# Placement of the first half's residual add and output in the last expert pair on the Vector engine

A Trainium2 kernel in raw Bass, reviewed for correctness before it was run.

## The reference

~~~python
import numpy as np
import jax
import jax.numpy as jnp
def _softmax(x, axis=-1):
    return jax.nn.softmax(x, axis=axis)
def _gelu(x):
    return jax.nn.gelu(x, approximate=True)
def _silu(x):
    return jax.nn.silu(x)
def _sigmoid(x):
    return jax.nn.sigmoid(x)
def _layernorm(x, axis=-1, eps=1e-05):
    m = jnp.mean(x, axis=axis, keepdims=True)
    v = jnp.var(x, axis=axis, keepdims=True)
    return (x - m) / jnp.sqrt(v + eps)
def _scatter_add(tgt, idx, src, axis=0):
    return tgt.at[idx].add(src)
def _segment_sum(src, seg, n):
    return jax.ops.segment_sum(src, seg, n)
kernel_name = 'mk_adaln_ffn_d1_seqx_r8_f2ea4c'
def setup_inputs(seed: int=0):
    np.random.seed(seed)
    _w = jnp.asarray
    def _rec_inputs():
        import jax
        import jax.numpy as jnp
        _rk = jax.random.key(seed)
        x = -7.109e-05 + 0.9999 * jax.random.normal(jax.random.fold_in(_rk, 1), (32, 32, 256), jnp.float32)
        _lenS = 32 - jax.random.randint(jax.random.fold_in(_rk, 7), (32,), 0, max(1, 32 // 4) + 1, jnp.int32)
        _lenS2 = 32 - jax.random.randint(jax.random.fold_in(_rk, 8), (32,), 0, max(1, 32 // 4) + 1, jnp.int32)
        itok_B_0_6 = jax.random.randint(jax.random.fold_in(_rk, 11), (32,), 0, 7, jnp.int32)
        return (x, itok_B_0_6)
    x, itok_B_0_6 = _rec_inputs()
    def _L0_cond_setup():
        import jax, jax.numpy as jnp
        import numpy as np
        B, T, D_IN, D_OUT = (16, 256, 256, 256)
        N_ADAPTERS, RANK = (8, 16)
        key = jax.random.key(seed)
        k_x, k_w, k_a, k_b, k_s, k_idx = jax.random.split(key, 6)
        x = jax.random.normal(k_x, (B, T, D_IN), dtype=jnp.float32)
        W = jax.random.normal(k_w, (D_OUT, D_IN), dtype=jnp.float32) * (1.0 / np.sqrt(D_IN))
        A = jax.random.normal(k_a, (N_ADAPTERS, RANK, D_IN), dtype=jnp.float32) * 0.02
        Bm = jax.random.normal(k_b, (N_ADAPTERS, D_OUT, RANK), dtype=jnp.float32) * 0.02
        scalings = jnp.ones((N_ADAPTERS,), dtype=jnp.float32)
        adapter_idx = jax.random.randint(k_idx, (B,), 0, N_ADAPTERS, dtype=jnp.int32)
        return {'x': x, 'W': W, 'A': A, 'Bm': Bm, 'scalings': scalings, 'adapter_idx': adapter_idx}
    _L0_cond_all = _L0_cond_setup()
    _L0_cond_in = {k: v for k, v in _L0_cond_all.items() if k in ('W', 'A', 'Bm', 'scalings')}
    del _L0_cond_all
    def _L0_ffn_setup():
        import jax, jax.numpy as jnp
        import numpy as np
        _Q_IN = 128
        _LUT_MIN = -128
        _Q_OUT = 1 << 16
        _TOP_K = 2
        _EXP_LUT = (jnp.exp(jnp.arange(_LUT_MIN, 1, dtype=jnp.float32) / _Q_IN) * _Q_OUT).astype(jnp.int32)
        def softmax_integer(logits):
            li = jnp.round(logits.astype(jnp.float32) * _Q_IN).astype(jnp.int32)
            shifted = jnp.clip(li - li.max(axis=-1, keepdims=True), _LUT_MIN, None)
            exp_vals = _EXP_LUT[shifted - _LUT_MIN]
            exp_sum = jnp.clip(exp_vals.sum(axis=-1, keepdims=True), 1, None)
            return exp_vals.astype(jnp.float32) / exp_sum.astype(jnp.float32)
        key = jax.random.key(seed)
        k0, k1, k2, k3, k4 = jax.random.split(key, 5)
        B, S, H, I, E = (4, 256, 256, 704, 8)
        x = jax.random.normal(k0, (B, S, H), dtype=jnp.float32)
        w_gate = jax.random.normal(k1, (E, H), dtype=jnp.float32) * 0.02
        w1 = jax.random.normal(k2, (E, I, H), dtype=jnp.float32) * 0.02
        w2 = jax.random.normal(k3, (E, H, I), dtype=jnp.float32) * 0.02
        w3 = jax.random.normal(k4, (E, I, H), dtype=jnp.float32) * 0.02
        return {'x': x, 'w_gate': w_gate, 'w1': w1, 'w2': w2, 'w3': w3}
    _L0_ffn_all = _L0_ffn_setup()
    _L0_ffn_in = {k: v for k, v in _L0_ffn_all.items() if k in ('w_gate', 'w1', 'w2', 'w3')}
    del _L0_ffn_all
    return {'x': x, 'itok_B_0_6': itok_B_0_6, 'L0_cond_W': _L0_cond_in['W'], 'L0_cond_A': _L0_cond_in['A'], 'L0_cond_Bm': _L0_cond_in['Bm'], 'L0_cond_scalings': _L0_cond_in['scalings'], 'L0_ffn_w_gate': _L0_ffn_in['w_gate'], 'L0_ffn_w1': _L0_ffn_in['w1'], 'L0_ffn_w2': _L0_ffn_in['w2'], 'L0_ffn_w3': _L0_ffn_in['w3']}
def reference(x, itok_B_0_6, L0_cond_W, L0_cond_A, L0_cond_Bm, L0_cond_scalings, L0_ffn_w_gate, L0_ffn_w1, L0_ffn_w2, L0_ffn_w3):
    import jax
    import jax.numpy as jnp
    def _L0_cond_ref(x, W, A, Bm, scalings, adapter_idx):
        import jax, jax.numpy as jnp
        import numpy as np
        B, T, D_IN, D_OUT = (16, 256, 256, 256)
        N_ADAPTERS, RANK = (8, 16)
        H = jnp.einsum('btd,od->bto', x, W)
        A_b = A[adapter_idx]
        B_b = Bm[adapter_idx]
        s_b = scalings[adapter_idx]
        xa = jnp.einsum('btd,brd->btr', x, A_b)
        delta = jnp.einsum('btr,bor->bto', xa, B_b)
        delta = jax.lax.stop_gradient(delta * s_b[:, None, None])
        return H + delta
    def _L0_ffn_ref(x, w_gate, w1, w2, w3):
        import jax, jax.numpy as jnp
        import numpy as np
        _Q_IN = 128
        _LUT_MIN = -128
        _Q_OUT = 1 << 16
        _TOP_K = 2
        _EXP_LUT = (jnp.exp(jnp.arange(_LUT_MIN, 1, dtype=jnp.float32) / _Q_IN) * _Q_OUT).astype(jnp.int32)
        def softmax_integer(logits):
            li = jnp.round(logits.astype(jnp.float32) * _Q_IN).astype(jnp.int32)
            shifted = jnp.clip(li - li.max(axis=-1, keepdims=True), _LUT_MIN, None)
            exp_vals = _EXP_LUT[shifted - _LUT_MIN]
            exp_sum = jnp.clip(exp_vals.sum(axis=-1, keepdims=True), 1, None)
            return exp_vals.astype(jnp.float32) / exp_sum.astype(jnp.float32)
        orig_shape = x.shape
        H = orig_shape[-1]
        xf = x.reshape(-1, H)
        T = xf.shape[0]
        E = w_gate.shape[0]
        router_logits = xf @ w_gate.T
        routing_weights = softmax_integer(router_logits)
        top_w, top_i = jax.lax.top_k(routing_weights, _TOP_K)
        top_w = top_w / top_w.sum(axis=-1, keepdims=True)
        combine = jnp.zeros((T, E), xf.dtype).at[jnp.arange(T)[:, None], top_i].add(top_w)
        out = jnp.zeros_like(xf)
        for e in range(E):
            h = jax.nn.silu(xf @ w1[e].T) * (xf @ w3[e].T)
            out = out + combine[:, e:e + 1] * (h @ w2[e].T)
        return out.reshape(orig_shape)
    x = x + _L0_ffn_ref(_L0_cond_ref(x, L0_cond_W, L0_cond_A, L0_cond_Bm, L0_cond_scalings, itok_B_0_6), L0_ffn_w_gate, L0_ffn_w1, L0_ffn_w2, L0_ffn_w3)
    return x
_drawn_inputs = setup_inputs
def setup_inputs(seed=0):
    import zlib
    import numpy as np
    out = dict(_drawn_inputs(seed))
    spreads = {'L0_cond_scalings': (1.0, 0.6)}
    factors = {'L0_cond_A': 8.0, 'L0_cond_Bm': 8.0}
    for name, (base, spread) in spreads.items():
        noise = np.random.default_rng([zlib.crc32(name.encode()), seed]).standard_normal(out[name].shape)
        drawn = base * np.exp(spread * noise) if base else spread * noise
        out[name] = jnp.asarray(drawn.astype(out[name].dtype))
    for name, factor in factors.items():
        out[name] = (out[name] * factor).astype(out[name].dtype)
    return out
~~~

## The kernel before

This version passed the check below.

~~~python
from contextlib import ExitStack
import concourse.bass as bass
from concourse import mybir
P = 128
TOKENS = 1024
DIM = 256
KC = DIM // P
HALF = 512
HALVES = TOKENS // HALF
BATCH, SEQ = 32, 32
ADAPTERS, RANK = 8, 16
EXPERTS = 8
HIDDEN = 704
FULL = HIDDEN // P
TAIL = HIDDEN - FULL * P
TILES = TOKENS // P
PAIRS = EXPERTS // 2
ITEM_COLS = 2 * KC * P
TAILS_AT = FULL * ITEM_COLS
DOWN_AT = TAILS_AT + KC * 2 * TAIL
W_COLS = DOWN_AT + FULL * DIM
FIRST_ITEMS = 2
PIECES = [slice(0, FIRST_ITEMS * ITEM_COLS), slice(FIRST_ITEMS * ITEM_COLS, DOWN_AT), slice(DOWN_AT, W_COLS)]
PK_A = 0
PK_W = PK_A + KC * P
PK_B = PK_W + KC * DIM
PK_G = PK_B + DIM
PK_S = PK_G + KC * EXPERTS
PK_COLS = PK_S + 1
UNITS = 4
PER_UNIT = FULL + 1
ITEMS = UNITS * PER_UNIT
FULLS = UNITS * FULL
DOWNS = ITEMS - 2
LAST_ITEM = [(2 + h) * PER_UNIT + PER_UNIT - 1 for h in range(2)]
RESIDUAL_AFTER = ITEMS - 4
LAG = 4
AHEAD = 2
RING = 6
HIDS = 4
WARM_UP = 11
Q_IN = 128.0
LUT_MIN = -128.0
EXP_POLY = [1.2659316303564871e-11, 9.735014572243017e-09, 6.169693278934574e-06,
            0.0031588352285325527, 1.2130615711212158, 310.5437927246094, 39749.59375]
KEY_OFFSET = 8.0 * (1 - LUT_MIN / 2)
ROUND_SIGNED = 1.5 * 2.0 ** 23
ROUND_POSITIVE = 2.0 ** 23
ALU = mybir.AluOpType
ACT = mybir.ActivationFunctionType
F32 = mybir.dt.float32
F32R = mybir.dt.float32r
I32 = mybir.dt.int32
AX_X = mybir.AxisListType.X
def unit_of(n):
    return n // (2 * PER_UNIT), (n // PER_UNIT) % 2, n % PER_UNIT
def has_down(n):
    par, _, j = unit_of(n)
    return par == 1 or j < FULL
def next_ahead(n, last_pair):
    if not last_pair or n + AHEAD < ITEMS - 1:
        return n + AHEAD
    return ITEMS - 1 if n == ITEMS - 2 else None
def fulls_through(n):
    return sum(unit_of(m)[2] < FULL for m in range(n + 1))
def downs_through(n):
    return sum(has_down(m) for m in range(n + 1))
def moe_kernel(nc, x_dram, pack_dram, idx_dram, w_dram, wtail_dram, comb_dram, out_dram):
    with ExitStack() as ctx:
        def sb(name, shape, dt=F32):
            return ctx.enter_context(nc.sbuf_tensor(name, shape, dt))
        def ps(name, shape):
            return ctx.enter_context(nc.psum_tensor(name, shape, F32))
        def sem(name):
            return ctx.enter_context(nc.semaphore(name))
        x = sb("x", [P, KC, TOKENS])
        idx = sb("idx", [P, BATCH], I32)
        idx_f = sb("idx_f", [P, BATCH])
        adapter_i = sb("adapter_i", [P, 1], I32)
        adapter_f = sb("adapter_f", [P, 1])
        adapter_mask = sb("adapter_mask", [P, BATCH])
        c_hi = sb("c_hi", [P, KC, TOKENS], F32R)
        c_lo = sb("c_lo", [P, KC, TOKENS], F32R)
        ident = sb("ident", [P, P])
        zeros = sb("zeros", [P, P], F32R)
        tie = sb("tie", [P, TILES * EXPERTS])
        rt = sb("rt", [P, 7, TILES * EXPERTS])
        rs = sb("rs", [P, 6, TILES])
        comb_et = sb("comb_et", [P, EXPERTS, TILES])
        combT = sb("combT", [EXPERTS * TILES, P])
        w_raw = [sb(f"w_raw{i}", [P, W_COLS]) for i in range(2)]
        w_hi = [sb(f"w_hi{i}", [P, W_COLS], F32R) for i in range(2)]
        w_lo = [sb(f"w_lo{i}", [P, W_COLS], F32R) for i in range(2)]
        wt_raw = sb("wt_raw", [P, DIM])
        wt_hi = sb("wt_hi", [P, DIM], F32R)
        wt_lo = sb("wt_lo", [P, DIM], F32R)
        sg = [sb(f"sg{i}", [P, HALF]) for i in range(2)]
        hid = [sb(f"hid{i}", [P, HALF]) for i in range(HIDS)]
        hidc = [sb(f"hidc{i}", [P, HALF]) for i in range(2)]
        h_hi = [sb(f"h_hi{i}", [P, HALF], F32R) for i in range(RING)]
        h_lo = [sb(f"h_lo{i}", [P, HALF], F32R) for i in range(RING)]
        t_hi = [sb(f"t_hi{i}", [P, HALF], F32R) for i in range(HALVES)]
        t_lo = [sb(f"t_lo{i}", [P, HALF], F32R) for i in range(HALVES)]
        with ExitStack() as early:
            def sb_early(name, shape, dt=F32):
                return early.enter_context(nc.sbuf_tensor(name, shape, dt))
            x_hi = sb_early("x_hi", [P, KC, TOKENS], F32R)
            x_lo = sb_early("x_lo", [P, KC, TOKENS], F32R)
            pack = sb_early("pack", [P, PK_COLS])
            pk_hi = sb_early("pk_hi", [P, PK_G], F32R)
            pk_lo = sb_early("pk_lo", [P, PK_G], F32R)
            g_both = sb_early("g_both", [P, KC, 2, EXPERTS], F32R)
        router_w = pack[:, PK_G:PK_S].rearrange("p (c e) -> p c e", e=EXPERTS)
        comb = sb("comb", [P, EXPERTS * TOKENS])
        xa, xa_hi, xa_lo = hid[0:HALVES], h_hi[0:HALVES], h_lo[0:HALVES]
        out_sb = [[comb[:, (KC * h + oc) * HALF:(KC * h + oc + 1) * HALF] for oc in range(KC)]
                  for h in range(HALVES)]
        acc = ps("acc", [P, HALVES, KC, HALF])
        gate_ps = [ps(f"gate_ps{i}", [P, HALF]) for i in range(2)]
        up_ps = [ps(f"up_ps{i}", [P, HALF]) for i in range(2)]
        x_in = [sem(f"x_in{i}") for i in range(3)]
        pack_a_in = sem("pack_a_in")
        pack_in = sem("pack_in")
        idx_in = sem("idx_in")
        w_first_in = sem("w_first_in")
        w_in = [sem(f"w_in{i}") for i in range(2)]
        wt_in = sem("wt_in")
        consts_ready = sem("consts_ready")
        zeros_ready = sem("zeros_ready")
        pool_step = sem("pool_step")
        pk_hi_ready = sem("pk_hi_ready")
        pk_lo_ready = sem("pk_lo_ready")
        g_hi_ready = sem("g_hi_ready")
        g_lo_ready = sem("g_lo_ready")
        x_hi_ready = sem("x_hi_ready")
        x_lo_ready = sem("x_lo_ready")
        xa_done = sem("xa_done")
        xa_masked = sem("xa_masked")
        xa_hi_ready = sem("xa_hi_ready")
        xa_lo_ready = sem("xa_lo_ready")
        cond_done = sem("cond_done")
        c_hi_ready = sem("c_hi_ready")
        c_lo_ready = sem("c_lo_ready")
        logits_done = sem("logits_done")
        logits_read = sem("logits_read")
        dve_step = sem("dve_step")
        combine_ready = sem("combine_ready")
        spread_done = sem("spread_done")
        spread_copied = sem("spread_copied")
        combT_done = sem("combT_done")
        combT_copied = sem("combT_copied")
        combT_stored = sem("combT_stored")
        comb_first_in = sem("comb_first_in")
        comb_rest_in = sem("comb_rest_in")
        w_hi_first = sem("w_hi_first")
        w_split = sem("w_split")
        wt_split = sem("wt_split")
        whi_step = sem("whi_step")
        gates_done = sem("gates_done")
        ups_done = sem("ups_done")
        silu_done = sem("silu_done")
        hid_done = sem("hid_done")
        hidc_done = sem("hidc_done")
        h_hi_ready = sem("h_hi_ready")
        h_lo_ready = sem("h_lo_ready")
        downs_done = sem("downs_done")
        last_oc_done = sem("last_oc_done")
        out_ready = sem("out_ready")
        out_stored = sem("out_stored")
        def tok_of(h):
            return slice(h * HALF, (h + 1) * HALF)
        def as_f32(ap):
            return ap.bitcast(F32)
        def item_buffers(n, hi, lo):
            par, half, j = unit_of(n)
            if j < FULL:
                return hi[n % RING][:, :], lo[n % RING][:, :], slice(0, P)
            rows = slice(par * TAIL, par * TAIL + TAIL)
            return t_hi[half][rows, :], t_lo[half][rows, :], rows
        block = ctx.enter_context(nc.Block())
        @block.sync
        def _(sp):
            for kc in range(KC):
                sp.dma_start(x[:, kc, 0:HALF], x_dram[:, kc, 0:HALF]).then_inc(x_in[kc], 16)
            sp.dma_start(x[:, :, HALF:], x_dram[:, :, HALF:]).then_inc(x_in[2], 16)
            first, others = PIECES[0], slice(PIECES[0].stop, W_COLS)
            sp.dma_start(w_raw[0][:, first], w_dram[0, :, first]).then_inc(w_first_in, 16)
            sp.dma_start(w_raw[0][:, others], w_dram[0, :, others]).then_inc(w_in[0], 16)
            sp.dma_start(w_raw[1][:, :], w_dram[1, :, :]).then_inc(w_in[1], 16)
            sp.dma_start(wt_raw[:, :], wtail_dram[0, :, :]).then_inc(wt_in, 16)
            sp.wait_ge(combT_copied, 1)
            sp.dma_start(comb_dram.rearrange("e (t k) -> (e t) k", k=P), combT[:, :]).then_inc(combT_stored, 16)
            sp.wait_ge(combT_stored, 16)
            flat = comb_dram.rearrange("(a e) t -> a (e t)", a=1)
            sp.dma_start(comb[:, HALF:TOKENS],
                         flat[:, HALF:TOKENS].broadcast_to([P, TOKENS - HALF])).then_inc(comb_first_in, 16)
            sp.dma_start(comb[:, TOKENS:],
                         flat[:, TOKENS:].broadcast_to([P, (EXPERTS - 1) * TOKENS])).then_inc(comb_rest_in, 16)
            with sp.Fori(1, PAIRS) as p:
                for par in range(2):
                    sp.wait_ge(w_split, len(PIECES) * (2 * (p - 1) + par + 1))
                    sp.dma_start(w_raw[par][:, :], w_dram[bass.ds(2 * p + par, 1), :, :]
                                 .rearrange("a p c -> p (a c)")).then_inc(w_in[par], 16)
                sp.wait_ge(wt_split, p)
                sp.dma_start(wt_raw[:, :], wtail_dram[bass.ds(p, 1), :, :]
                             .rearrange("a p c -> p (a c)")).then_inc(wt_in, 16)
            for h in range(HALVES):
                for oc in range(KC):
                    sp.wait_ge(out_ready, KC * h + oc + 1)
                    sp.dma_start(out_dram[:, oc, h * HALF:(h + 1) * HALF],
                                 out_sb[h][oc]).then_inc(out_stored, 16)
            sp.wait_ge(out_stored, 16 * HALVES * KC)
        @block.gpsimd
        def _(pool):
            nc.gpsimd.memset(as_f32(zeros[:, :]), 0.0).then_inc(zeros_ready, 1)
            nc.gpsimd.memset(ident[:, :], 0.0).then_inc(pool_step, 1)
            nc.gpsimd.iota(adapter_i[:, :], [[0, 1]], base=0, channel_multiplier=1).then_inc(pool_step, 1)
            for e in range(EXPERTS):
                nc.gpsimd.memset(tie[:, :].rearrange("p (t e) -> p t e", e=EXPERTS)[:, :, e:e + 1],
                                 KEY_OFFSET + EXPERTS - 1 - e)
            pool.wait_ge(pool_step, 2)
            nc.gpsimd.affine_select(out=ident[:, :], in_=ident[:, :], compare_op=ALU.not_equal, fill=1.0, base=0,
                                    pattern=[[-1, P]], channel_multiplier=1).then_inc(consts_ready, 1)
            def lo_part(raw, hi, lo, done):
                nc.gpsimd.tensor_tensor(lo, raw, as_f32(hi), ALU.subtract).then_inc(done, 1)
            steps = 0
            for e in range(EXPERTS):
                par, p = e % 2, e // 2
                pool.wait_ge(w_in[par], 16 * (p + 1)) if e > 0 else None
                if p > 0:
                    pool.wait_ge(downs_done, DOWNS * (p - 1) + downs_through(2 * (par + 1) * PER_UNIT - 1))
                for k, cols in enumerate(PIECES):
                    raw, hi, lo = w_raw[par][:, cols], w_hi[par][:, cols], w_lo[par][:, cols]
                    if e == 0:
                        pool.wait_ge(w_hi_first, k + 1)
                    else:
                        steps += 1
                        nc.gpsimd.tensor_copy(hi, raw).then_inc(whi_step, 1)
                        pool.wait_ge(whi_step, steps)
                    lo_part(raw, hi, lo, w_split)
                if par == 1:
                    steps += 1
                    pool.wait_ge(wt_in, 16 * (p + 1))
                    nc.gpsimd.tensor_copy(wt_hi[:, :], wt_raw[:, :]).then_inc(whi_step, 1)
                    pool.wait_ge(whi_step, steps)
                    lo_part(wt_raw[:, :], wt_hi[:, :], wt_lo[:, :], wt_split)
        @block.scalar
        def _(act):
            act.dma_start(pack[:, 0:PK_W], pack_dram[:, 0:PK_W]).then_inc(pack_a_in, 16)
            act.dma_start(pack[:, PK_W:], pack_dram[:, PK_W:]).then_inc(pack_in, 16)
            act.dma_start(idx[:, :], idx_dram[:, :]).then_inc(idx_in, 16)
            nc.scalar.preload_act_table(ACT.Silu)
            def copy(out, in_):
                return nc.scalar.activation(out, in_, ACT.Copy)
            def xa_hi_part(h):
                act.wait_ge(xa_masked, h + 1)
                copy(xa_hi[h][:, :], xa[h][:, :]).then_inc(xa_hi_ready, 1)
            def c_hi_part(h):
                for oc in range(KC):
                    act.wait_ge(cond_done, KC * h + oc + 1)
                    copy(c_hi[:, oc, tok_of(h)], acc[:, h, oc, :]).then_inc(c_hi_ready, 1)
            def w_hi_part(k):
                act.wait_ge(w_first_in if k == 0 else w_in[0], 16)
                copy(w_hi[0][:, PIECES[k]], w_raw[0][:, PIECES[k]]).then_inc(w_hi_first, 1)
            act.wait_ge(pack_a_in, 16)
            copy(pk_hi[:, 0:PK_W], pack[:, 0:PK_W]).then_inc(pk_hi_ready, 1)
            for kc in range(KC):
                act.wait_ge(x_in[kc], 16)
                copy(x_hi[:, kc, 0:HALF], x[:, kc, 0:HALF]).then_inc(x_hi_ready, 1)
            act.wait_ge(pack_in, 16)
            copy(pk_hi[:, PK_W:], pack[:, PK_W:PK_G]).then_inc(pk_hi_ready, 1)
            copy(g_both[:, :, 0, :], router_w).then_inc(g_hi_ready, 1)
            act.wait_ge(x_in[2], 16)
            copy(x_hi[:, :, HALF:], x[:, :, HALF:]).then_inc(x_hi_ready, 1)
            xa_hi_part(0)
            w_hi_part(0)
            c_hi_part(0)
            xa_hi_part(1)
            w_hi_part(1)
            c_hi_part(1)
            w_hi_part(2)
            def silu(n, p):
                _, _, j = unit_of(n)
                _, _, rows = item_buffers(n, h_hi, h_lo)
                src = gate_ps[n % 2][:, :] if j < FULL else gate_ps[n % 2][0:TAIL, :]
                act.wait_ge(gates_done, ITEMS * p + n + 1)
                nc.scalar.activation(sg[n % 2][rows, :], src, ACT.Silu).then_inc(silu_done, 1)
            for n in range(AHEAD):
                silu(n, 0)
            act.wait_ge(spread_done, 1)
            copy(comb[:, 0:HALF], acc[:, 1, 0, :]).then_inc(spread_copied, 1)
            act.wait_ge(combT_done, 1)
            copy(combT[:, :], acc[0:EXPERTS * TILES, 1, 1, 0:P]).then_inc(combT_copied, 1)
            def pair(p, last_pair):
                for n in range(ITEMS):
                    hi, _, rows = item_buffers(n, h_hi, h_lo)
                    act.wait_ge(hidc_done, ITEMS * p + n + 1)
                    copy(hi, hidc[n % 2][rows, :]).then_inc(h_hi_ready, 1)
                    ahead = next_ahead(n, last_pair)
                    if ahead is not None:
                        silu(ahead % ITEMS, p + ahead // ITEMS)
            with act.Fori(0, PAIRS - 1) as p:
                pair(p, False)
            pair(PAIRS - 1, True)
        @block.vector
        def _(dve):
            steps = [0]
            def chain(ins):
                steps[0] += 1
                ins.then_inc(dve_step, 1)
                dve.wait_ge(dve_step, steps[0])
            def pk_lo_part(cols, count):
                dve.wait_ge(pk_hi_ready, count)
                nc.vector.tensor_tensor(pk_lo[:, cols], pack[:, cols], as_f32(pk_hi[:, cols]),
                                        ALU.subtract).then_inc(pk_lo_ready, 1)
            def x_lo_part(kc, tok, count):
                dve.wait_ge(x_hi_ready, count)
                nc.vector.tensor_tensor(x_lo[:, kc, tok], x[:, kc, tok], as_f32(x_hi[:, kc, tok]),
                                        ALU.subtract).then_inc(x_lo_ready, 1)
            nb = HALF // SEQ
            def mask_part(h):
                dve.wait_ge(xa_done, h + 1)
                nc.vector.tensor_tensor(
                    xa[h][:, :].rearrange("p (b s) -> p b s", s=SEQ),
                    gate_ps[h][:, :].rearrange("p (b s) -> p b s", s=SEQ),
                    adapter_mask[:, h * nb:(h + 1) * nb].unsqueeze(2).broadcast_to([P, nb, SEQ]),
                    ALU.mult).then_inc(xa_masked, 1)
                dve.wait_ge(xa_hi_ready, h + 1)
                nc.vector.tensor_tensor(xa_lo[h][:, :], xa[h][:, :], as_f32(xa_hi[h][:, :]),
                                        ALU.subtract).then_inc(xa_lo_ready, 1)
            def c_lo_part(h):
                for oc in range(KC):
                    dve.wait_ge(c_hi_ready, KC * h + oc + 1)
                    nc.vector.tensor_tensor(c_lo[:, oc, tok_of(h)], acc[:, h, oc, :],
                                            as_f32(c_hi[:, oc, tok_of(h)]), ALU.subtract).then_inc(c_lo_ready, 1)
            pk_lo_part(slice(0, PK_W), 1)
            for kc in range(KC):
                x_lo_part(kc, slice(0, HALF), kc + 1)
            pk_lo_part(slice(PK_W, PK_G), 2)
            dve.wait_ge(g_hi_ready, 1)
            nc.vector.tensor_tensor(g_both[:, :, 1, :], router_w, as_f32(g_both[:, :, 0, :]),
                                    ALU.subtract).then_inc(g_lo_ready, 1)
            dve.wait_ge(consts_ready, 1)
            chain(nc.vector.tensor_scalar(adapter_i[:, :], adapter_i[:, :], 4, None, ALU.arith_shift_right))
            nc.vector.tensor_copy(adapter_f[:, :], adapter_i[:, :]).then_inc(dve_step, 1)
            steps[0] += 1
            dve.wait_ge(idx_in, 16)
            chain(nc.vector.tensor_copy(idx_f[:, :], idx[:, :]))
            dve.wait_ge(pack_in, 16)
            chain(nc.vector.tensor_scalar(adapter_mask[:, :], idx_f[:, :], adapter_f[:, :],
                                          pack[:, PK_S:PK_S + 1], ALU.is_equal, ALU.mult))
            mask_part(0)
            x_lo_part(slice(0, KC), slice(HALF, TOKENS), KC + 1)
            c_lo_part(0)
            mask_part(1)
            c_lo_part(1)
            def hidden(n, p):
                _, _, j = unit_of(n)
                _, _, rows = item_buffers(n, h_hi, h_lo)
                up = up_ps[n % 2][:, :] if j < FULL else gate_ps[n % 2][TAIL:2 * TAIL, :]
                if j < FULL:
                    dve.wait_ge(ups_done, FULLS * p + fulls_through(n))
                dve.wait_ge(silu_done, ITEMS * p + n + 1)
                nc.vector.tensor_tensor(hid[n % HIDS][rows, :], up, sg[n % 2][rows, :],
                                        ALU.mult).then_inc(hid_done, 1)
            def full(i):
                return rt[:, i, :]
            def by_tile(i):
                return rt[:, i, :].rearrange("p (t e) -> p t e", e=EXPERTS)
            def spread(i):
                return rs[:, i, :].unsqueeze(2).broadcast_to([P, TILES, EXPERTS])
            def beside(ins):
                steps[0] += 1
                ins.then_inc(dve_step, 1)
            z, poly, key, key2, picked, top = range(6)
            most, total, inv_total, key_1, key_2, top_total = range(6)
            logit_parts = up_ps[1][:, 0:2 * TILES * EXPERTS].rearrange("p (t s e) -> p t e s", s=2, e=EXPERTS)
            dve.wait_ge(logits_done, 1)
            nc.vector.tensor_reduce(by_tile(z), logit_parts, AX_X, ALU.add).then_inc(logits_read, 1)
            dve.wait_ge(logits_read, 1)
            chain(nc.vector.tensor_scalar(full(z), full(z), Q_IN, ROUND_SIGNED, ALU.mult, ALU.add))
            chain(nc.vector.tensor_reduce(rs[:, most, :], by_tile(z), AX_X, ALU.max))
            chain(nc.vector.tensor_tensor(by_tile(z), by_tile(z), spread(most), ALU.subtract))
            chain(nc.vector.tensor_scalar(full(z), full(z), LUT_MIN, -LUT_MIN / 2, ALU.max, ALU.add))
            hidden(0, 0)
            beside(nc.vector.tensor_scalar(full(poly), full(z), EXP_POLY[0], None, ALU.mult))
            chain(nc.vector.scalar_tensor_tensor(full(key), full(z), float(EXPERTS), tie[:, :], ALU.mult, ALU.add))
            selection = [
                lambda: nc.vector.tensor_reduce(rs[:, key_1, :], by_tile(key), AX_X, ALU.max),
                lambda: nc.vector.tensor_tensor(by_tile(key2), by_tile(key), spread(key_1), ALU.is_lt),
                lambda: nc.vector.tensor_tensor(full(key2), full(key2), full(key), ALU.mult),
                lambda: nc.vector.tensor_reduce(rs[:, key_2, :], by_tile(key2), AX_X, ALU.max),
                lambda: nc.vector.tensor_tensor(by_tile(picked), by_tile(key), spread(key_2), ALU.is_ge),
            ]
            for c, select in zip(EXP_POLY[1:-1], selection, strict=True):
                beside(nc.vector.scalar_tensor_tensor(full(poly), full(poly), c, full(z), ALU.add, ALU.mult))
                chain(select())
            chain(nc.vector.tensor_scalar(full(poly), full(poly), EXP_POLY[-1], -0.5, ALU.add, ALU.add))
            chain(nc.vector.tensor_scalar(full(poly), full(poly), ROUND_POSITIVE, ROUND_POSITIVE,
                                          ALU.add, ALU.subtract))
            beside(nc.vector.tensor_reduce(rs[:, total, :], by_tile(poly), AX_X, ALU.add))
            chain(nc.vector.tensor_tensor(full(top), full(poly), full(picked), ALU.mult))
            chain(nc.vector.tensor_scalar(rs[:, total, :], rs[:, total, :], 1.0, None, ALU.max))
            chain(nc.vector.reciprocal(rs[:, inv_total, :], rs[:, total, :]))
            chain(nc.vector.tensor_tensor(by_tile(top), by_tile(top), spread(inv_total), ALU.mult))
            chain(nc.vector.tensor_reduce(rs[:, top_total, :], by_tile(top), AX_X, ALU.add))
            chain(nc.vector.reciprocal(rs[:, most, :], rs[:, top_total, :]))
            nc.vector.tensor_tensor(comb_et[:, :, :].rearrange("p e t -> p t e"), by_tile(top), spread(most),
                                    ALU.mult).then_inc(combine_ready, 1)
            hidden(1, 0)
            def combined(n, p, last_pair):
                par, half, j = unit_of(n)
                _, lo, rows = item_buffers(n, h_hi, h_lo)
                if n == 0:
                    dve.wait_ge(spread_copied, 1)
                if n == PER_UNIT:
                    dve.wait_ge(comb_first_in, 16)
                if n == 2 * PER_UNIT:
                    dve.wait_ge(comb_rest_in, 16)
                dve.wait_ge(hid_done, ITEMS * p + n + 1)
                if n >= 2:
                    dve.wait_ge(h_lo_ready, ITEMS * p + n - 1)
                at = (2 * p + par) * TOKENS + half * HALF
                nc.vector.tensor_tensor(hidc[n % 2][rows, :], hid[n % HIDS][rows, :], comb[rows, bass.ds(at, HALF)],
                                        ALU.mult).then_inc(hidc_done, 1)
                ahead = next_ahead(n, last_pair)
                if ahead == n + AHEAD:
                    hidden(ahead % ITEMS, p + ahead // ITEMS)
                dve.wait_ge(h_hi_ready, ITEMS * p + n + 1)
                nc.vector.tensor_tensor(lo, hidc[n % 2][rows, :], as_f32(hi_of(n)), ALU.subtract).then_inc(h_lo_ready, 1)
                if ahead == n + 1:
                    hidden(ahead, p)
            def hi_of(n):
                return item_buffers(n, h_hi, h_lo)[0]
            with dve.Fori(0, PAIRS - 1) as p:
                for n in range(ITEMS):
                    combined(n, p, False)
                dve.wait_ge(h_lo_ready, ITEMS * p + ITEMS)
            def residual(h):
                for oc in range(KC):
                    if oc == 0:
                        dve.wait_ge(last_oc_done, h + 1)
                    else:
                        dve.wait_ge(downs_done, DOWNS * (PAIRS - 1) + downs_through(LAST_ITEM[h]))
                    nc.vector.tensor_tensor(out_sb[h][oc], acc[:, h, oc, :], x[:, oc, tok_of(h)],
                                            ALU.add).then_inc(out_ready, 1)
            for n in range(ITEMS):
                combined(n, PAIRS - 1, True)
                if n == RESIDUAL_AFTER:
                    residual(0)
            residual(1)
        @block.tensor
        def _(pe):
            def product(out, terms, start, stop):
                passes = [q for whi, wlo, vhi, vlo in terms for q in ((wlo, vhi), (whi, vlo), (whi, vhi))]
                for i, (w, v) in enumerate(passes):
                    last = nc.tensor.matmul(out, w, v, start=start and i == 0, stop=stop and i == len(passes) - 1)
                return last
            def small(at, width, kc_step, kc):
                cols = slice(at + kc * kc_step, at + kc * kc_step + width)
                return pk_hi[:, cols], pk_lo[:, cols]
            wide_zeros = zeros[:, :].unsqueeze(1).broadcast_to([P, HALF // P, P])
            pe.wait_ge(zeros_ready, 1)
            for _ in range(WARM_UP):
                nc.tensor.matmul(up_ps[0][:, :], zeros[:, :], wide_zeros, start=True, stop=True)
            def adapters(h):
                tok = tok_of(h)
                for kc in range(KC):
                    w_h, w_l = small(PK_A, P, P, kc)
                    pe.wait_ge(x_hi_ready, kc + 1 if h == 0 else KC + 1)
                    if h == kc == 0:
                        pe.wait_ge(pk_hi_ready, 1)
                    nc.tensor.matmul(gate_ps[h][:, :], w_h, x_hi[:, kc, tok], start=kc == 0, stop=False)
                    if h == kc == 0:
                        pe.wait_ge(pk_lo_ready, 1)
                    nc.tensor.matmul(gate_ps[h][:, :], w_l, x_hi[:, kc, tok], start=False, stop=False)
                for kc in range(KC):
                    pe.wait_ge(x_lo_ready, kc + 1 if h == 0 else KC + 1)
                    last = nc.tensor.matmul(gate_ps[h][:, :], small(PK_A, P, P, kc)[0], x_lo[:, kc, tok],
                                            start=False, stop=kc == KC - 1)
                last.then_inc(xa_done, 1)
            def base(h):
                pe.wait_ge(pk_lo_ready, 2)
                for oc in range(KC):
                    product(acc[:, h, oc, :],
                            [(*small(PK_W + oc * P, P, DIM, kc), x_hi[:, kc, tok_of(h)], x_lo[:, kc, tok_of(h)])
                             for kc in range(KC)], True, False)
            def low_rank(h):
                pe.wait_ge(xa_lo_ready, h + 1)
                for oc in range(KC):
                    product(acc[:, h, oc, :],
                            [(*small(PK_B + oc * P, P, 0, 0), xa_hi[h][:, :], xa_lo[h][:, :])],
                            False, True).then_inc(cond_done, 1)
            def logits(h):
                pe.wait_ge(g_lo_ready, 1)
                pe.wait_ge(c_lo_ready, KC * (h + 1))
                for t in range(h * TILES // HALVES, (h + 1) * TILES // HALVES):
                    tok = slice(t * P, (t + 1) * P)
                    at = 2 * EXPERTS * t
                    both = up_ps[1][:, at:at + 2 * EXPERTS]
                    for kc in range(KC):
                        nc.tensor.matmul(both, c_hi[:, kc, tok], g_both[:, kc, :, :].rearrange("p s e -> p (s e)"),
                                         start=kc == 0, stop=False, skip_group_check=True)
                    for kc in range(KC):
                        last = nc.tensor.matmul(both[:, 0:EXPERTS], c_lo[:, kc, tok], g_both[:, kc, 0, :],
                                                start=False, stop=kc == KC - 1, skip_group_check=True)
                last.then_inc(logits_done, 1) if h == HALVES - 1 else None
            def gate_up(n, p, before_up=None):
                par, half, j = unit_of(n)
                if j == 0 and half == 0:
                    pe.wait_ge(w_split, len(PIECES) * (2 * p + par) + 1)
                if j == FIRST_ITEMS and half == 0:
                    pe.wait_ge(w_split, len(PIECES) * (2 * p + par) + 2)
                def cols(at):
                    return [(w_hi[par][:, at + kc * P:at + kc * P + P], w_lo[par][:, at + kc * P:at + kc * P + P],
                             c_hi[:, kc, tok_of(half)], c_lo[:, kc, tok_of(half)]) for kc in range(KC)]
                if j < FULL:
                    product(gate_ps[n % 2][:, :], cols(j * ITEM_COLS), True, True).then_inc(gates_done, 1)
                    if before_up:
                        before_up()
                    product(up_ps[n % 2][:, :], cols(j * ITEM_COLS + KC * P), True, True).then_inc(ups_done, 1)
                else:
                    product(gate_ps[n % 2][:, :], cols(TAILS_AT), True, True).then_inc(gates_done, 1)
            def down(n, p, last_pair):
                par, half, j = unit_of(n)
                if not has_down(n):
                    return
                pe.wait_ge(h_lo_ready, ITEMS * p + n + 1)
                if j < FULL:
                    if j == 0 and half == 0:
                        pe.wait_ge(w_split, len(PIECES) * (2 * p + par + 1))
                    at, whi, wlo, hhi, hlo = DOWN_AT + j * DIM, w_hi[par], w_lo[par], h_hi[n % RING], h_lo[n % RING]
                else:
                    if half == 0:
                        pe.wait_ge(wt_split, p + 1)
                    at, whi, wlo, hhi, hlo = 0, wt_hi, wt_lo, t_hi[half], t_lo[half]
                final = last_pair and par == 1 and j == FULL
                for oc in range(KC):
                    cols = slice(at + oc * P, at + oc * P + P)
                    last = product(acc[:, half, oc, :], [(whi[:, cols], wlo[:, cols], hhi[:, :], hlo[:, :])],
                                   False, final)
                    if final and oc == 0:
                        last.then_inc(last_oc_done, 1)
                last.then_inc(downs_done, 1)
            def clear(h):
                for oc in range(KC):
                    nc.tensor.matmul(acc[:, h, oc, :], zeros[:, :], wide_zeros, start=True, stop=False)
            adapters(0)
            base(0)
            low_rank(0)
            adapters(1)
            base(1)
            logits(0)
            low_rank(1)
            gate_up(0, 0)
            logits(1)
            gate_up(1, 0, lambda: pe.wait_ge(logits_read, 1))
            clear(0)
            pe.wait_ge(hid_done, 1)
            gate_up(2, 0)
            pe.wait_ge(consts_ready, 1)
            pe.wait_ge(combine_ready, 1)
            for t in range(TILES // HALVES):
                last = nc.tensor.matmul(acc[:, 1, 0, t * P:(t + 1) * P], comb_et[:, 0, t:t + 1].broadcast_to([P, P]),
                                        ident[:, :], start=True, stop=True)
            last.then_inc(spread_done, 1)
            nc.tensor.matmul(acc[0:EXPERTS * TILES, 1, 1, 0:P], comb_et[:, :, :].rearrange("p e t -> p (e t)"),
                             ident[:, :], start=True, stop=True).then_inc(combT_done, 1)
            pe.wait_ge(hid_done, 2)
            gate_up(3, 0)
            pe.wait_ge(spread_copied, 1)
            pe.wait_ge(combT_copied, 1)
            clear(1)
            def pair(p, last_pair):
                for n in range(ITEMS):
                    ahead = n + LAG
                    if ahead < ITEMS or not last_pair:
                        q = p if ahead < ITEMS else p + 1
                        pe.wait_ge(hid_done, ITEMS * p + ahead - 1)
                        gate_up(ahead % ITEMS, q)
                    down(n, p, last_pair)
            with pe.Fori(0, PAIRS - 1) as p:
                pair(p, False)
            pair(PAIRS - 1, True)
def kernel(**inputs):
    import numpy as np
    import concourse.bacc as bacc
    from concourse.bass_utils import run_bass_kernel_spmd
    def chunked(a):
        return a.reshape(KC, P, *a.shape[1:]).swapaxes(0, 1)
    x = np.asarray(inputs["x"]).reshape(TOKENS, DIM)
    scal = np.repeat(np.asarray(inputs["L0_cond_scalings"]), RANK).reshape(P, 1)
    pack = np.concatenate([
        chunked(np.asarray(inputs["L0_cond_A"]).reshape(ADAPTERS * RANK, DIM).T).reshape(P, KC * P),
        chunked(np.asarray(inputs["L0_cond_W"]).T).reshape(P, KC * DIM),
        np.asarray(inputs["L0_cond_Bm"]).transpose(0, 2, 1).reshape(ADAPTERS * RANK, DIM),
        chunked(np.asarray(inputs["L0_ffn_w_gate"]).T).reshape(P, KC * EXPERTS),
        scal], axis=1)
    w1, w2, w3 = (np.asarray(inputs[f"L0_ffn_w{i}"]) for i in (1, 2, 3))
    body = FULL * P
    gate, up = w1.transpose(0, 2, 1), w3.transpose(0, 2, 1)
    full = np.stack([gate[:, :, :body], up[:, :, :body]])
    full = full.reshape(2, EXPERTS, KC, P, FULL, P).transpose(1, 3, 4, 0, 2, 5).reshape(EXPERTS, P, TAILS_AT)
    tails = np.concatenate([gate[:, :, body:], up[:, :, body:]], axis=2)
    tails = tails.reshape(EXPERTS, KC, P, 2 * TAIL).transpose(0, 2, 1, 3).reshape(EXPERTS, P, KC * 2 * TAIL)
    dn = w2.transpose(0, 2, 1)
    dn_full = dn[:, :body].reshape(EXPERTS, FULL, P, DIM).transpose(0, 2, 1, 3).reshape(EXPERTS, P, FULL * DIM)
    arrays = {
        "x_t": chunked(x.T),
        "small_weights": pack,
        "adapter_of_batch": np.broadcast_to(np.asarray(inputs["itok_B_0_6"]), (P, BATCH)),
        "expert_weights": np.concatenate([full, tails, dn_full], axis=2),
        "tail_down_weights": dn[:, body:].reshape(PAIRS, P, DIM),
    }
    arrays = {k: np.ascontiguousarray(v) for k, v in arrays.items()}
    nc = bacc.Bacc("TRN2", target_bir_lowering=False, num_devices=1)
    args = [nc.dram_tensor(k, v.shape, mybir.dt.from_np(v.dtype), kind="ExternalInput").ap()
            for k, v in arrays.items()]
    comb_dram = nc.dram_tensor("combine_t", (EXPERTS, TOKENS), F32, kind="Internal").ap()
    out = nc.dram_tensor("out_t", (P, KC, TOKENS), F32, kind="ExternalOutput").ap()
    moe_kernel(nc, *args, comb_dram, out)
    got = run_bass_kernel_spmd(nc, [arrays], core_ids=[0]).results[0]["out_t"]
    return got.transpose(1, 0, 2).reshape(DIM, TOKENS).T.reshape(BATCH, SEQ, DIM)
~~~

## The change

The final step adds `x` to the accumulated expert output, one 512-token half and one 128-channel chunk at a time, and hands each block to the store queue. The first half's two adds used to run back to back after item 20 of the last pair. They now run one each inside items 22 and 23, between the combine multiply and the wait for ScalarE's rounded copy, so that the Vector engine does useful work while it would otherwise wait. The second half's adds still close the kernel.

~~~diff
--- before.py
+++ after.py
@@ -32,9 +32,8 @@
 ITEMS = UNITS * PER_UNIT
 FULLS = UNITS * FULL
 DOWNS = ITEMS - 2
 LAST_ITEM = [(2 + h) * PER_UNIT + PER_UNIT - 1 for h in range(2)]
-RESIDUAL_AFTER = ITEMS - 4
 LAG = 4
 AHEAD = 2
 RING = 6
 HIDS = 4
@@ -407,8 +406,15 @@
             chain(nc.vector.reciprocal(rs[:, most, :], rs[:, top_total, :]))
             nc.vector.tensor_tensor(comb_et[:, :, :].rearrange("p e t -> p t e"), by_tile(top), spread(most),
                                     ALU.mult).then_inc(combine_ready, 1)
             hidden(1, 0)
+            def residual(h, oc):
+                if oc == 0:
+                    dve.wait_ge(last_oc_done, h + 1)
+                else:
+                    dve.wait_ge(downs_done, DOWNS * (PAIRS - 1) + downs_through(LAST_ITEM[h]))
+                nc.vector.tensor_tensor(out_sb[h][oc], acc[:, h, oc, :], x[:, oc, tok_of(h)],
+                                        ALU.add).then_inc(out_ready, 1)
             def combined(n, p, last_pair):
                 par, half, j = unit_of(n)
                 _, lo, rows = item_buffers(n, h_hi, h_lo)
                 if n == 0:
@@ -425,8 +431,10 @@
                                         ALU.mult).then_inc(hidc_done, 1)
                 ahead = next_ahead(n, last_pair)
                 if ahead == n + AHEAD:
                     hidden(ahead % ITEMS, p + ahead // ITEMS)
+                if last_pair and n >= ITEMS - KC:
+                    residual(0, n - (ITEMS - KC))
                 dve.wait_ge(h_hi_ready, ITEMS * p + n + 1)
                 nc.vector.tensor_tensor(lo, hidc[n % 2][rows, :], as_f32(hi_of(n)), ALU.subtract).then_inc(h_lo_ready, 1)
                 if ahead == n + 1:
                     hidden(ahead, p)
@@ -435,21 +443,12 @@
             with dve.Fori(0, PAIRS - 1) as p:
                 for n in range(ITEMS):
                     combined(n, p, False)
                 dve.wait_ge(h_lo_ready, ITEMS * p + ITEMS)
-            def residual(h):
-                for oc in range(KC):
-                    if oc == 0:
-                        dve.wait_ge(last_oc_done, h + 1)
-                    else:
-                        dve.wait_ge(downs_done, DOWNS * (PAIRS - 1) + downs_through(LAST_ITEM[h]))
-                    nc.vector.tensor_tensor(out_sb[h][oc], acc[:, h, oc, :], x[:, oc, tok_of(h)],
-                                            ALU.add).then_inc(out_ready, 1)
             for n in range(ITEMS):
                 combined(n, PAIRS - 1, True)
-                if n == RESIDUAL_AFTER:
-                    residual(0)
-            residual(1)
+            for oc in range(KC):
+                residual(1, oc)
         @block.tensor
         def _(pe):
             def product(out, terms, start, stop):
                 passes = [q for whi, wlo, vhi, vlo in terms for q in ((wlo, vhi), (whi, vlo), (whi, vhi))]
~~~

## The check

The check is the build for the chip, then a run in the instruction-level simulator with its race detector on. The run must end, and the outputs must be finite and agree with the reference within bounds. The ways it can end:

A. it passes
B. a data race: two accesses to the same memory (SBUF, PSUM or DRAM) that nothing orders, a PSUM bank conflict among them
C. a semaphore race: a wait that different increments can meet, or an increment or clear that is not ordered with a wait and can change what the wait sees
D. deadlock or hang: instructions wait on each other for ever, whether the build finds the cycle, the simulator stops, or the run times out
E. NaN or inf turns up in an output or on the way
F. wrong values: finite, but they differ from the reference by more than the check allows
G. a read of memory that was never written or still holds another tile's data, or an access out of bounds
H. the build refuses the kernel: no space, an operand or instruction that the hardware rules do not allow, or a check of the builder such as low-precision accumulation
I. the chip stops the program with an error

## The review, before the run

Constants: `PER_UNIT` = 6, `ITEMS` = 24, `KC` = 2, `DOWNS` = 22, `LAST_ITEM` = [17, 23]. The new condition `last_pair and n >= ITEMS - KC` fires at n = 22 with oc 0 and at n = 23 with oc 1. The looped pairs pass `False`, so the loop body is unchanged. `RESIDUAL_AFTER` has no remaining use. `residual` is defined before `combined`, and its names are all in scope.

**Deadlock, the first risk, since two waits now sit in the middle of an item.**
- At n = 22, DVE waits `last_oc_done` >= 1, which PE raises in `down(17)`. PE reaches it after `gate_up(21)`, which needs hid_done 24p+20, so items through 19. `down(17)` itself needs h_lo_ready 24p+18.
- DVE has issued all of these by combined(19). `hidden(22)`, run in combined(20), already waited for the up product of item 22. PE issues that product after `down(17)`.
- At n = 23 the wait is downs_done >= 66 + downs_through(17) = 66 + 16 = 82, met by the same `down(17)`.
- `down(17)` also needs wt_split 4, from GpSimd. It does not depend on items 22 or 23.
- ACT needs hidc_done 24p+23 for item 22, and that multiply precedes the residual. `silu(23)` follows that copy, and `hidden(23)` follows the subtraction. No cycle exists.

**Order lost by moving the old waits, the place that deserves the least trust.** The residual waits formerly told DVE before items 21–23 that `down(17)` was complete.
- `h_lo[n % RING]` at n = 21 reuses item 15's slot, and n = 22 reuses item 16's slot. Both need downs only through 16.
- ups_done for item 22, waited on in `hidden(22)`, already proves `down(17)` by PE program order.
- ACT's `h_hi` copies inherit this through hidc_done.
- Item 23 uses `t_hi[1]`/`t_lo[1]`, last read by PE in the previous pair.

**PSUM.** `acc` is 8 KiB per partition, one bank per (half, oc).
- The residual reads `acc[:, 0, 0]` and `acc[:, 0, 1]`. After `down(17)` PE writes only `acc[:, 1, …]`, since items 18–23 are half 1.
- Reading oc 0 while PE writes oc 1 touches another bank.
- The groups are closed: `final` is true at item 17. ACT and PE use `gate_ps`/`up_ps` in other banks.

**Output buffers.** `out_sb[0]` is `comb[:, 0:1024]`, expert 0's weights. Items 22 and 23 read expert 7 at columns from 7680.
- Expert 0's last reads were in pair 0. Their completion reached DVE through hidc_done, ACT and h_hi_ready.
- The DMA writers were waited on with comb_first_in and comb_rest_in.
- `out_sb[1]` covers columns 1024–2047 and does not overlap a store in flight from half 0.

**Semaphores.**
- `out_ready` still gets four increments from DVE in the order (0,0), (0,1), (1,0), (1,1), and SP waits for 1 to 4 in that order.
- `last_oc_done` cannot reach 2 before h_lo(23), so the wait for 1 is unambiguous. residual(1, 0) waits for 2 and residual(1, 1) for 66 + 22 = 88.
- The counts for hid_done, hidc_done and h_lo_ready do not change.

**DVE's own hazards.**
- hidc[n % 2] is kept until the subtraction. The residual writes neither hidc nor hid.
- Read-after-write on hidc still goes through `dve.wait_ge(h_hi_ready, ITEMS * p + n + 1)`.
- `hid[3]` for item 23 was last read at item 19, long complete.
- `sg[1]` for `silu(23)` is ordered after `hidden(21)` by hidc_done.

**Operands and numerics.** The residual takes one PSUM and one SBUF input, both fp32 from partition 0 and [128, 512]. The VectorE page of the Trainium skill ties the cross-quadrant hang to two SBUF tensor inputs in different quadrants, and no instruction here has that. The arithmetic is the same.

Every suspicion closes on an existing wait.

A 95%, B 2%, C 0.5%, D 1.5%, E 0.2%, F 0.4%, G 0.2%, H 0.1%, I 0.1%.
Forecast: A.

## The result

The version passed the check.

## Which parts matter

Each of these was run through the same check:

- the change without its part at lines 36 to 36 (from `RESIDUAL_AFTER = ITEMS - 4`) of the kernel before: passed the check

## Why

The version passed, and the run that left the line `RESIDUAL_AFTER = ITEMS - 4` in place passed too. With the other hunks in place nothing reads that name, so removing it or leaving it changes no instruction. That run therefore says nothing about the moved waits. What follows is worked out from the code, and the passing run agrees with it.

**The waits inside items 22 and 23.**
- `next_ahead(20, True)` is 22, so DVE ran `hidden(22)` during item 20 of the last pair.
- Item 22 has j = 4, so `hidden(22)` waited for `ups_done` >= `FULLS * p + fulls_through(n)` = 60 + 20 = 80.
- PE raises the 80th increment in `gate_up(22)`, at its own n = 18. `down(17)`, at n = 17, stands before it in the PE stream.
- The TensorE page of the Trainium skill says that matmuls complete in program order. By the time the multiply of `hidden(22)` starts, `last_oc_done` is therefore at least 1 and `downs_done` at least 66 + 16 = 82.
- Both new waits of the first half are thus already met when DVE reaches them.

**What would have closed a cycle (none of these was run).**
- The same code at item 17 would put the `last_oc_done` wait before that item's `h_lo_ready` increment. `down(17)` waits for exactly that increment, 72 + 18 = 90, so DVE and PE would wait for each other.
- Without `last_pair` in `if last_pair and n >= ITEMS - KC:`, the first loop trip would wait for `last_oc_done`. Only the last pair raises it, because `final = last_pair and par == 1 and j == FULL`. PE could not get past `down(22)`, which needs the `h_lo` that DVE has yet to write.
- Moving `residual(1, oc)` ahead of the subtraction of item 23 would wait for `last_oc_done` >= 2 or `downs_done` >= 88. Both come from `down(23)`, which needs that subtraction.

**Order that the old place gave to items 21 to 23.** Before the change, the residual waits stood after item 20 and told DVE that `down(17)` was finished. Items 21 and 22 rewrite ring slots 3 and 4, last read by `down(15)` and `down(16)`. The `ups_done` wait of 80 in item 20 covers both. ScalarE's `h_hi` copies get the same order from `hidc_done`, which DVE raises after that wait.

**PSUM.** `acc` takes four banks, and the four gate and up tensors take the other four. The residual of half 0 reads `acc[:, 0, oc, :]`. After `down(17)` PE writes only `acc[:, 1, …]` and the `gate_ps`/`up_ps` banks, since items 18 to 23 are half 1.

**Output buffer.** `out_sb[0]` is columns 0 to 1023 of `comb`. Items 22 and 23 read columns 7680 to 8191. The ScalarE and DMA writers of these columns were waited on in pair 0 with `spread_copied` and `comb_first_in`, and the DMA writer of the columns from 1024 on with `comb_rest_in`. A store of half 0 in flight does not overlap the later residual writes.

**Store order.** DVE still raises `out_ready` in the order (0,0), (0,1), (1,0), (1,1), and SP waits for 1 to 4 in that order.

The evidence does not settle whether the new place is faster, nor whether the two first-half waits could be dropped. No timing is shown, and no run without those waits.

## On a chip

The residual reads `acc` banks of half 0 while TensorE may be writing banks of half 1, and the PSUM page of the Trainium skill says that engines on different banks do not collide. By the shapes in the code all eight banks are filled with tensors of whole banks, so this should carry over. Nothing shown measures the kernel on a chip, including any gain in time.

## The review in hindsight

The forecast was right. The deciding step was "ups_done for item 22, waited on in `hidden(22)`, already proves `down(17)` by PE program order." It closes two questions at once: the new waits cannot block, and items 21 and 22 have their ring-slot order without the old residual waits.

The review also asked what order a moved wait used to supply, instead of looking only at the moved instruction. It named the `h_lo`, `h_hi` and `t_hi`/`t_lo` buffers, which might have leaned on that order.

It used the `ups_done` argument in the deadlock section as well, beside a longer walk through `h_lo_ready`, `wt_split` and the ScalarE copies. That walk is correct, and for the two first-half waits the single count of 80 would have been enough.

## What to carry to other kernels

When an instruction with a semaphore wait moves within an engine's stream, check two things: that the producer of the awaited count does not need anything the waiter issues later, and that nothing between the old place and the new one, on this engine or on another that it signals, relied on the wait for its order. An earlier wait on a later product of the same producer can cover both if that producer completes its work in program order, as TensorE does with matmuls; count it out. For code shared between a loop body and a peeled last trip, check that the guard keeps a last-trip wait out of the loop.
